# A change to a kernel

A Trainium2 kernel in raw Bass. Each change is traced through the code before it is run; then its result is given, and at the end why.

## The inputs

From the reference program:

~~~python
kernel_name = 'mk_flamingo_gated_d1_seqx_r8_996d9e'
~~~

The reference program's inputs, by name, type and shape:

~~~text
x: float32 [64, 128, 128]
ctx_768: float32 [64, 120, 96]
g_xattn: float32 [1]
g_ffn: float32 [1]
L0_xattn_Wq: float32 [128, 128]
L0_xattn_bq: float32 [128]
L0_xattn_Wk: float32 [96, 128]
L0_xattn_bk: float32 [128]
L0_xattn_Wv: float32 [96, 128]
L0_xattn_bv: float32 [128]
L0_xattn_Wo: float32 [128, 128]
L0_xattn_bo: float32 [128]
L0_ffn_n1_w: float32 [128]
L0_ffn_n2_w: float32 [128]
L0_ffn_wq: float32 [128, 128]
L0_ffn_wk: float32 [128, 128]
L0_ffn_wv: float32 [128, 128]
L0_ffn_wo: float32 [128, 128]
L0_ffn_qn_w: float32 [8]
L0_ffn_kn_w: float32 [8]
L0_ffn_gate_w: float32 [4, 128]
L0_ffn_e0_up: float32 [256, 128]
L0_ffn_e0_down: float32 [128, 256]
L0_ffn_e1_w1: float32 [256, 128]
L0_ffn_e1_w2: float32 [256, 128]
L0_ffn_e1_down: float32 [128, 256]
L0_ffn_e2_l1: float32 [256, 128]
L0_ffn_e2_l2: float32 [256, 256]
L0_ffn_e2_l3: float32 [256, 256]
L0_ffn_e2_l4: float32 [128, 256]
L0_ffn_e3_down: float32 [128, 128]
L0_ffn_e3_up: float32 [256, 128]
L0_ffn_e3_out: float32 [128, 256]
~~~

## The kernel

This version passes the check below. Parts that the changes do not touch are left out, as marked.

~~~python
from contextlib import ExitStack
import numpy as np
import concourse.bass as bass
from concourse import mybir
F32 = mybir.dt.float32
BF16 = mybir.dt.bfloat16
F32R = mybir.dt.float32r
ALU = mybir.AluOpType
ACT = mybir.ActivationFunctionType
AX = mybir.AxisListType
P = 128
SEQS = 64
KV = 120
DC = 96
H = 16
HD = 8
E = 4
HID = 256
KEEP = 32
UP = P - KEEP
G = 4
NG = SEQS // G
TOK = G * P
CT = G * KV
HT = 4
NT = H // HT
VW = HD + 1
SPLIT = 3
HIGH_LOW = {"q": (0, 1, 0), "k": (0, 0, 1)}
LN_EPS = 1e-5
RMS_EPS = 1.1920929e-07
SCALE = float(HD) ** -0.5
MASKED = -1e30
F32_MAX = float(np.finfo(np.float32).max)
WCOLS = [("Wq", P), ("Wk", P), ("Wv", P), ("Wo", P), ("wqk", 2 * P), ("wv", P), ("wo", UP), ("gate", P),
         ("e0_up", HID), ("e1_w1", HID), ("e1_w2", HID), ("e2_l1", HID), ("e2_l2", 2 * HID), ("e2_l3", 2 * HID),
         ("e3_down", P), ("e3_up", HID),
         ("down0", 2 * UP), ("down1", 2 * UP), ("down2", 2 * UP), ("down3", 2 * UP)]
VCOLS = ["bq", "bk", "n1", "n2", "qn", "kn", "gx", "gf"]
ROWS = ["bv", "bo"]
M_FILLS = [("e1_w1", 0), ("e1_w2", 0), ("e1_w1", 1), ("e1_w2", 1), ("e2_l1", 0), ("e2_l1", 1), ("e0_up", 0), ("e0_up", 1),
           ("down", 1), ("e2_l2", 0), ("e2_l2", 1), ("down", 0), ("e3_down", 0), ("e2_l3", 0), ("e2_l3", 1),
           ("e3_up", 0), ("e3_up", 1)]
LATE_FILLS = [("down", 2), ("down", 3)]
HID_AT = {"e1": 0, "e2_l1": 2, "e0_up": 4, "e2_l2": 0, "e3_down": 4, "e2_l3": 6, "e3_up": 8}
DOWN_OF = {0: "e0_up", 1: "e1", 2: "e2_l3", 3: "e3_up"}
RINGS = {"s1": ["s1a", "s1b"], "s2": ["s2a", "s2b"], "x": ["xa", "xb"],
         "x4": ["xa", "xb", "t", "pv"],
         "pvA": ["pv"], "n": ["s1b", "s1a"], "pvB": ["s1a", "pv"], "tA": ["t"], "tB": ["t", "s1b"]}
BANKS = ["s1a", "s1b", "s2a", "s2b", "xa", "xb", "pv", "t"]
S1B_EARLY = 10
def first_scores():
    a, b = ([(p, "s1", (b, c), "s1") for b in range(G) for c in range(NT)] for p in "AB")
    fills = [("M", "fill", f, "x4") for f in M_FILLS]
    between = {
        0: [("M", "squares", 0, None)],
        1: [("B", "v", 0, "x4"), ("M", "norm", 0, None), ("B", "qT", 0, "x4")],
        2: [("B", "kT", 0, "x4")],
        3: [("M", "xfT", 0, "x4")],
        4: [("M", "copy", 0, None), ("B", "copy", 0, None), ("M", "logits", 0, "x4"), fills.pop(0), fills.pop(0)],
        5: [fills.pop(0), fills.pop(0), ("M", "gates", 0, None)],
        6: [fills.pop(0)],
        7: [fills.pop(0), ("M", "gates", 1, None)],
        8: [("A", "v", 0, "x4"), ("M", "gates", 2, None)],
        9: [fills.pop(0), ("M", "gates", 3, None)],
        10: [fills.pop(0), ("M", "gates", 4, None)],
        11: [fills.pop(0), ("B", "norm", 0, None), ("A", "base", 0, None)],
    }
    for i in range(12, len(a)):
        between[i] = [fills.pop(0)]
    s = []
    for i, tile in enumerate(a):
        s += [tile] + between[i]
    s += [("A", "mT", 0, "x4"), ("N", "load", 0, None)]
    left = S1B_EARLY
    for i, fill in enumerate(fills):
        n = left // (len(fills) - i)
        s += [fill] + b[S1B_EARLY - left:S1B_EARLY - left + n]
        left -= n
    return s
def second_scores():
    tiles = [(p, b, c) for p in "AB" for b in range(G) for c in range(NT)]
    left = [("B", "s1", (b, c), "s1") for b in range(G) for c in range(NT)][S1B_EARLY:]
    later = {i: [tile] for i, tile in enumerate(left)}
    later[len(left)] = [("B", "mT", 0, "x")]
    later[5].append(("N", "stats", 0, None))
    later[9] = [("N", "norm", 0, None)]
    later[12] = [("N", "xT", 0, "n")]
    later[14] = [("N", "q", 0, "n")]
    later[16] = [("N", "k", 0, "n")]
    later[17] = [("N", "stacks", 0, None)]
    for i, (p, b, c) in enumerate(tiles):
        later.setdefault(i + 2, []).append((p, "pv", (b, c), "pv" + p if c == NT - 1 else None))
        if c == NT - 1:
            later.setdefault(i + 4, []).append((p, "oT", b, "t" + p))
            late = p == "A" and b < G - 1
            later.setdefault(i + 5 + late, []).append((p, "nT", b, "x"))
            later.setdefault(i + 6 + late, []).append((p, "wo", b, "x"))
    n = G * NT + 5
    later[n + 1].append(("A", "stats", 0, None))
    later[n + 4].append(("A", "norm", 0, None))
    later[n + 6].append(("A", "hT", 0, "x"))
    for b in range(G):
        later[n + 7 + b].append(("A", "qk", b, "x"))
    later[n + 10].append(("A", "squares", 0, None))
    later.setdefault(n + 13, []).append(("M", "fill", LATE_FILLS[0], "x"))
    later.setdefault(n + 15, []).append(("A", "sums", 0, None))
    s = []
    for i in range(len(tiles) + 6):
        if i < len(tiles):
            p, b, c = tiles[i]
            s.append((p, "s2", (b, c), "s2"))
        s += later.get(i, [])
    last = s.pop(s.index(("B", "wo", G - 1, "x")))
    s += [("M", "fill", LATE_FILLS[1], "x"), last]
    return s + [("B", "out", 0, None), ("A", "scale", 0, None), ("M", "store", 0, None)]
def schedule_of_a_step():
    return first_scores() + second_scores()
SCHEDULE = schedule_of_a_step()
def bank_of_each_use():
    at, out = dict.fromkeys(RINGS, 0), {}
    for part, work, index, ring in SCHEDULE:
        if ring:
            out[part, work, index] = RINGS[ring][at[ring] % len(RINGS[ring])]
            at[ring] += 1
    return out
BANK = bank_of_each_use()
def uses_before(parts, key=None):
    n = dict.fromkeys(BANKS, 0)
    for part, work, index, ring in SCHEDULE:
        if (part, work, index) == key:
            break
        if ring and part in parts:
            n[BANK[part, work, index]] += 1
    return n
PARTS = "NABM"
RAMP = [(-1, "N"), (0, "NA"), (1, "NAB")]
LOOP = (2, NG - 1)
TAIL = [(NG - 1, "ABM"), (NG, "BM"), (NG + 1, "M")]
class Step:
    def __init__(self, t, parts):
        self.t, self.parts = t, parts
        self.works = [(p, w, i) for p, w, i, _ in SCHEDULE if p in parts]
        self.before = {k: uses_before(parts, k)[BANK[k]] for k in self.works if k in BANK}
        full = uses_before(PARTS)
        self.base = dict.fromkeys(BANKS, 0)
        for t0, p in RAMP + TAIL:
            if parts == PARTS or t0 >= t:
                continue
            for b, n in uses_before(p).items():
                self.base[b] += n
        if parts == PARTS:
            ramp = {b: sum(uses_before(p)[b] for _, p in RAMP) for b in BANKS}
            self.base = {b: t * full[b] + (ramp[b] - LOOP[0] * full[b]) for b in BANKS}
        elif t >= LOOP[1]:
            for b in BANKS:
                self.base[b] += (LOOP[1] - LOOP[0]) * full[b]
    def group(self, part):
        return self.t + 1 - PARTS.index(part)
    def first(self, part):
        return self.parts != PARTS and self.group(part) == 0
    def fills(self, *key):
        return self.base[BANK[key]] + self.before[key] + 1
    def drains(self, sources, fill=None):
        uses = {}
        for key in sources:
            uses[BANK[key]] = max(uses.get(BANK[key], 0), self.before[key] + 1)
        if fill is not None:
            uses[BANK[fill]] = max(uses.get(BANK[fill], 0), self.before[fill])
        pairs = [(bank, self.base[bank] + n) for bank, n in uses.items()]
        return [(bank, n) for bank, n in pairs if not isinstance(n, int) or n > 0]
def run_steps(engine, step):
    for t, parts in RAMP:
        step(Step(t, parts))
    with engine.Fori(*LOOP) as t:
        step(Step(t, PARTS))
    for t, parts in TAIL:
        step(Step(t, parts))
def build(nc, x, ctxT, weights, vcols, rows, out):
    ctx = ExitStack()
    with ctx:
        def sb(name, shape, dt=F32):
            return ctx.enter_context(nc.sbuf_tensor(name, shape, dt))
        def sem(name):
            return ctx.enter_context(nc.semaphore(name))
        psum = {b: ctx.enter_context(nc.psum_tensor(f"ps_{b}", [P, 512], F32)) for b in BANKS}
        filled = {b: sem(f"filled_{b}") for b in BANKS}
        drained = {b: sem(f"drained_{b}") for b in BANKS}
        W = sb("W", [P, sum(n for _, n in WCOLS)])
        at, w = 0, {}
        for name, n in WCOLS:
            w[name] = W[:, at:at + n]
            at += n
        vc = sb("vc", [P, len(VCOLS)])
        col = {n: vc[:, i:i + 1] for i, n in enumerate(VCOLS)}
        rw = sb("rw", [P, len(ROWS) * P])
        bv, bo = rw[:, 0:P], rw[:, P:2 * P]
        tg = sb("tg", [P, 2])
        gx, gf = tg[:, 0:1], tg[:, 1:2]
        qns = sb("qns", [P, 1])
        gxbo = sb("gxbo", [P, P])
        identf = sb("identf", [P, P])
        identb = sb("identb", [P, P], BF16)
# ... lines 204 to 208 left out
        xt, xn, x1, xy, x2, ym = (sb(n, [P, G, P]) for n in ("xt", "xn", "x1", "xy", "x2", "ym"))
        hb = sb("hb", [P, G, P])
        ctT = sb("ctT", [DC, CT])
        xnT, xfT = (sb(n, [P, TOK]) for n in ("xnT", "xfT"))
# ... lines 213 to 216 left out
        scratch = {p + o: nc.dram_tensor(f"scratch_{p}{o}", [P * SPLIT, TOK], F32, kind="Internal").ap() for p in "AB" for o in "qk"}
# ... lines 218 to 222 left out
        V = {p: sb("V" + p, [P, G, H, VW]) for p in "AB"}
# ... lines 224 to 226 left out
        qk = sb("qk", [P, G, 2 * P])
# ... lines 228 to 231 left out
        sq = sb("sq", [P, G, 2 * P])
# ... lines 233 to 241 left out
        hs, hr = sb("hs", [P, 2 * H * G]), sb("hr", [P, 2 * H * G])
        ssM, msM, rM = sb("ssM", [P, G]), sb("msM", [P, G]), sb("rM", [P, G])
        lg = sb("lg", [P, 8, G, E])
        sm = sb("sm", [P, 5, G])
        cmp = sb("cmp", [P, 2, G, E, E])
        gates = sb("gates", [P, G, E])
        const_loaded = sem("const_loaded")
        setup_dve, setup_pool, setup_act = sem("setup_dve"), sem("setup_pool"), sem("setup_act")
        setup_pool_chain = sem("setup_pool_chain")
        x_loaded, ctx_loaded, stored = sem("x_loaded"), sem("ctx_loaded"), sem("stored")
        kd_loaded = {p: sem("kd_loaded" + p) for p in "AB"}
        stacks_loaded = {p: sem("stacks_loaded" + p) for p in "AB"}
        m_loaded = {p: sem("m_loaded" + p) for p in "AB"}
        cast_ready = {p: sem("cast_ready" + p) for p in "AB"}
# ... lines 256 to 259 left out
        x2_ready, sq_ready, hs_ready, root_ready, hr_ready, qk_ready = (sem(n) for n in ("x2_ready", "sq_ready", "hs_ready", "root_ready", "hr_ready", "qk_ready"))
# ... lines 261 to 264 left out
        GROUP_KD, GROUP_STACKS, GROUP_M, USE_STORED = 16 * H, 16 * 2 * HT, 16 * HT, 16 * SPLIT
        def uses_of_split(st, part):
            g = st.group(part)
            if part == "N":
                return 0 if st.first("N") else 2 * g - 1
            return min(2 * g + 2, 2 * NG - 1) if isinstance(g, int) else 2 * g + 2
        SETUP_DVE, SETUP_POOL, SETUP_ACT = 1, 1, 1
        GATE_STEPS = 16
        block = ctx.enter_context(nc.Block())
        @block.sync
        def _(sp):
            sp.dma_start(W[:], weights).then_inc(const_loaded, 16)
            sp.dma_start(vc[:], vcols).then_inc(const_loaded, 16)
            sp.dma_start(rw[:], rows).then_inc(const_loaded, 16)
            def store_split(st, part, to, o):
                g = st.group(part)
                if not st.first(part):
                    sp.wait_ge(stacks_loaded[to], g * GROUP_STACKS)
                key = (part, {"N": o, "B": o + "T"}[part], 0)
                sp.wait_ge(drained[BANK[key]], st.fills(*key))
                width = G * keys[to] if o == "k" else TOK
                rows3 = scratch[to + o].rearrange("(p s) t -> p s t", s=SPLIT)
                for s in range(SPLIT):
                    sp.dma_start(rows3[:, s, 0:width], split[o][:, HIGH_LOW[o][s], 0:width].bitcast(F32)).then_inc(split_stored[o], 16)
            def load_stacks(st, part, to):
                n = uses_of_split(st, part)
                sp.wait_ge(split_stored["q"], n * USE_STORED + USE_STORED)
                sp.wait_ge(split_stored["k"], n * USE_STORED + USE_STORED)
                rows = HD * SPLIT
                for j in range(HT):
                    at = slice(32 * j, 32 * j + rows)
                    q, k = (scratch[to + o].rearrange("(c j r) t -> j r c t", j=HT, r=rows)[j] for o in "qk")
                    sp.dma_start(qd[to][at, j, :, :].bitcast(F32), q).then_inc(stacks_loaded[to], 16)
                    sp.dma_start(kst[to][at, :, :].bitcast(F32), k[:, :, 0:G * keys[to]]).then_inc(stacks_loaded[to], 16)
            def load_block_diagonal_keys(st, part, to):
                sp.wait_ge(cast_ready[to], st.group(part) * 2 + 2)
                for h in range(H):
                    r = slice(h * HD, h * HD + HD)
                    sp.dma_start(kd[to][r, h, :], kTb[to][r, :]).then_inc(kd_loaded[to], 16)
            def step(st):
                for part, work, index in st.works:
                    g = st.group(part)
                    if (part, work) == ("N", "load"):
                        if not st.first("N"):
                            sp.wait_ge(xn_ready, g)
                            sp.wait_ge(x1_base, g)
                        sp.dma_start(xt[:], x[bass.ds(g * G, G), :, :].rearrange("b t d -> t b d")).then_inc(x_loaded, 16)
                        sp.dma_start(ctT[:], ctxT[:, bass.ds(g * CT, CT)]).then_inc(ctx_loaded, 16)
                    elif (part, work) == ("N", "k"):
                        load_block_diagonal_keys(st, "N", "A")
                        store_split(st, "N", "A", "q")
                        store_split(st, "N", "A", "k")
                        if st.parts == "N":
                            load_stacks(st, "N", "A")
                    elif (part, work) == ("N", "stacks") and st.parts != "N":
                        sp.wait_ge(filled[BANK["A", "s2", (G - 1, NT - 1)]], st.fills("A", "s2", (G - 1, NT - 1)))
                        load_stacks(st, "N", "A")
                    elif (part, work) == ("B", "kT"):
                        load_block_diagonal_keys(st, "B", "B")
                        store_split(st, "B", "B", "q")
                        store_split(st, "B", "B", "k")
                        load_stacks(st, "B", "B")
                    elif work == "mT":
                        sp.wait_ge(drained[BANK[part, "mT", 0]], st.fills(part, "mT", 0))
                        for j in range(HT):
                            row = 32 * j + HD * SPLIT
                            sp.dma_start(qd[part][row:row + 1, j, :, :].rearrange("p c (b q) -> p (c b) q", b=G).bitcast(F32),
                                         mTr[part][j * NT * G:(j + 1) * NT * G, :].bitcast(F32)).then_inc(m_loaded[part], 16)
            sp.wait_ge(setup_pool, SETUP_POOL)
            sp.wait_ge(setup_dve, SETUP_DVE)
            run_steps(sp, step)
        @block.gpsimd
        def _(pool):
            chain = [0]
            def link(ins):
                chain[0] += 1
                ins.then_inc(setup_pool_chain, 1)
                pool.wait_ge(setup_pool_chain, chain[0])
# ... lines 343 to 354 left out
            link(pool.memset(one[:], 1.0))
            link(pool.memset(lower[:], 0.0))
            for e in range(E):
                if e:
                    link(pool.memset(lower[:, e * E:e * E + e], 1.0))
            pool.wait_ge(setup_act, SETUP_ACT)
            link(pool.tensor_tensor(gxbo[:], bo, gx.to_broadcast([P, P]), ALU.mult))
            pool.memset(V["A"][:, :, :, HD:VW], 1.0)
            link(pool.memset(V["B"][:, :, :, HD:VW], 1.0))
            pool.memset(rB[:], 0.0).then_inc(setup_pool, 1)
            pool.wait_ge(setup_pool, 1)
            ones = one[:].rearrange("p (a b) -> p a b", a=1).to_broadcast([P, G, P])
            def step(st):
                for part, work, index in st.works:
                    g = st.group(part)
                    if (part, work) == ("N", "norm"):
                        pool.wait_ge(a_stats, g * 3 + 3)
                        pool.tensor_tensor(rsA[:], veA[:], neg_half[:], ALU.pow).then_inc(a_rstd, 1)
                    elif (part, work) == ("M", "squares"):
                        pool.wait_ge(y_ready, g + 1)
                        pool.tensor_tensor(sqM, x2[:], x2[:], ALU.mult).then_inc(m_sq, 1)
                    elif (part, work) == ("M", "copy"):
                        if not st.first("M"):
                            pool.wait_ge(stored, g * 16)
                        pool.tensor_tensor(ym[:], xy[:], ones, ALU.mult).then_inc(y_copied, 1)
                    elif (part, work) == ("M", "norm"):
                        pool.wait_ge(m_ms, g * 2 + 2)
                        pool.tensor_tensor(rM[:], msM[:], neg_half[:], ALU.pow).then_inc(m_r, 1)
                    elif (part, work) == ("B", "copy"):
                        pool.wait_ge(b_stats, g * 3 + 3)
                        if not st.first("B"):
                            pool.wait_ge(y_copied, g)
                        pool.tensor_tensor(xy[:], x1[:], ones, ALU.mult).then_inc(x1_copied, 1)
                    elif (part, work) == ("A", "stats"):
                        pool.wait_ge(b_stats, g * 3 + 3)
                        pool.tensor_tensor(rB[:, 0], veB[:], neg_half[:], ALU.pow).then_inc(b_pow, 1)
                        pool.wait_ge(b_pow, g * 5 + 1)
                        pool.tensor_tensor(rB[:, 1], rB[:, 0], rB[:, 0], ALU.mult).then_inc(b_pow, 1)
                        pool.wait_ge(b_pow, g * 5 + 2)
                        pool.tensor_tensor(rB[:, 2], rB[:, 1], mvB[:, :, 1], ALU.mult).then_inc(b_pow, 1)
                        pool.wait_ge(b_pow, g * 5 + 3)
                        pool.tensor_tensor(rB[:, 3], rB[:, 2], rms_eps[:], ALU.add).then_inc(b_pow, 1)
                        pool.wait_ge(b_pow, g * 5 + 4)
                        pool.tensor_tensor(rB[:, 4], rB[:, 3], neg_half[:], ALU.pow).then_inc(b_pow, 1)
                        pool.wait_ge(b_pow, g * 5 + 5)
                        pool.tensor_tensor(rB[:, 5], rB[:, 4], rB[:, 0], ALU.mult).then_inc(b_rs, 1)
                    elif (part, work) == ("A", "base"):
                        if not st.first("A"):
                            pool.wait_ge(x2_ready, g)
                            pool.wait_ge(x1_copied, g)
                        pool.wait_ge(x_loaded, g * 16 + 16)
                        pool.tensor_tensor(x1[:], xt[:], gxbo[:].rearrange("p (a d) -> p a d", a=1).to_broadcast([P, G, P]),
                                           ALU.add).then_inc(x1_base, 1)
                    elif (part, work) == ("A", "squares"):
                        for bank, n in st.drains([("A", "qk", b) for b in range(G)]):
                            pool.wait_ge(drained[bank], n)
                        pool.tensor_tensor(sq[:], qk[:], qk[:], ALU.mult).then_inc(sq_ready, 1)
                    elif (part, work) == ("M", "store"):
                        for bank, n in st.drains([("M", "fill", ("down", e)) for e in range(E)]):
                            pool.wait_ge(drained[bank], n)
                        pool.dma_start(out[bass.ds(g * G, G), :, :].rearrange("b t d -> t b d"), ym[:]).then_inc(stored, 16)
            run_steps(pool, step)
            pool.wait_ge(stored, NG * 16)
        @block.scalar
        def _(act):
            act.wait_ge(const_loaded, 48)
            nc.scalar.activation(tg[:], vc[:, len(VCOLS) - 2:len(VCOLS)], ACT.Tanh).then_inc(setup_act, 1)
            act.wait_ge(setup_dve, SETUP_DVE)
            def queries_or_keys(st, part, to, o, **affine):
                key = (part, {"N": o, "B": o + "T"}[part], 0)
                width = G * keys[to] if o == "k" else TOK
                bank = psum[BANK[key]][:, 0:width]
                act.wait_ge(filled[BANK[key]], st.fills(*key))
                nc.scalar.activation((qTb if o == "q" else kTb)[to][:], bank, ACT.Identity, **affine).then_inc(cast_ready[to], 1)
                n = uses_of_split(st, part)
                if not isinstance(n, int) or n > 0:
                    act.wait_ge(split_stored[o], n * USE_STORED)
                nc.scalar.activation(split[o][:, 0, 0:width], bank, ACT.Identity, **affine).then_inc(high_ready[o], 1)
            def step(st):
                for part, work, index in st.works:
# ... lines 435 to 437 left out
                    if (part, work) == ("N", "xT"):
                        act.wait_ge(full, st.fills(*key))
                        nc.scalar.activation(xnT[:], bank[:], ACT.Copy).then_inc(done, 1)
                    elif (part, work) == ("N", "q"):
                        queries_or_keys(st, "N", "A", "q", bias=col["bq"])
                    elif (part, work) == ("N", "k"):
                        queries_or_keys(st, "N", "A", "k", bias=col["bk"])
                    elif (part, work) == ("M", "norm"):
                        act.wait_ge(m_r, g + 1)
                        for b in range(G):
                            ins = nc.scalar.activation(xf[:, b, :], x2[:, b, :], ACT.Copy, scale=rM[:, b:b + 1])
                        ins.then_inc(xf_ready, 1)
                    elif (part, work) == ("M", "xfT"):
                        act.wait_ge(full, st.fills(*key))
                        nc.scalar.activation(xfT[:], bank[:], ACT.Identity, scale=col["n2"]).then_inc(done, 1)
                    elif (part, work) == ("A", "hT"):
                        act.wait_ge(full, st.fills(*key))
                        nc.scalar.activation(hT[:], bank[:], ACT.Identity, scale=col["n1"]).then_inc(done, 1)
                    elif (part, work) == ("A", "qk"):
                        act.wait_ge(full, st.fills(*key))
                        nc.scalar.activation(qk[:, index, :], bank[:, 0:2 * P], ACT.Copy).then_inc(done, 1)
                    elif (part, work) == ("B", "v"):
                        act.wait_ge(full, st.fills(*key))
                        nc.scalar.activation(V["B"][:, :, :, 0:HD].rearrange("p b h d -> p (b h) d"),
                                             bank[:].rearrange("p (n d) -> p n d", d=HD), ACT.Copy).then_inc(done, 1)
                    elif (part, work) == ("A", "sums"):
                        act.wait_ge(hs_ready, g * 2 + 2)
                        nc.scalar.activation(hr[:], hs[:], ACT.Sqrt).then_inc(root_ready, 1)
                    elif (part, work) == ("B", "qT"):
                        queries_or_keys(st, "B", "B", "q", scale=qns[:])
# ... lines 468 to 500 left out
        def _(dve):
            def statistics(src, stats_of, mv, ve, stats, g):
                for b in range(G):
                    ins = nc.vector.bn_stats(stats_of[:, b, :], src[:, b, :])
                ins.then_inc(stats, 1)
                dve.wait_ge(stats, g * 3 + 1)
                nc.vector.memset(sm[:, 4, 3:4], 0.0)
                for b in range(G):
                    ins = nc.vector.bn_aggr(mv[:, b, :], stats_of[:, b, :])
                ins.then_inc(stats, 1)
                dve.wait_ge(stats, g * 3 + 2)
                nc.vector.tensor_scalar(ve[:], mv[:, :, 1], LN_EPS, None, ALU.add).then_inc(stats, 1)
            def low_part(st, part, to, o, affine, scalar):
                key = (part, {"N": o, "B": o + "T"}[part], 0)
                width = G * keys[to] if o == "k" else TOK
                dve.wait_ge(high_ready[o], uses_of_split(st, part) + 1)
                nc.vector.scalar_tensor_tensor(out=split[o][:, 1, 0:width], in0=psum[BANK[key]][:, 0:width], scalar=scalar,
                                               in1=split[o][:, 0, 0:width].bitcast(F32), op0=affine, op1=ALU.subtract)\
                    .then_inc(drained[BANK[key]], 1)
            def step(st):
                for part, work, index in st.works:
# ... lines 522 to 550 left out
                    elif (part, work) == ("M", "squares"):
                        dve.wait_ge(m_sq, g + 1)
                        nc.vector.tensor_reduce(ssM[:], sqM, AX.X, ALU.add).then_inc(m_ms, 1)
                        dve.wait_ge(m_ms, g * 2 + 1)
                        nc.vector.tensor_scalar(msM[:], ssM[:], 1.0 / P, RMS_EPS, ALU.mult, ALU.add).then_inc(m_ms, 1)
                    elif (part, work) in (("N", "q"), ("N", "k")):
                        low_part(st, "N", "A", work, ALU.add, col["b" + work])
                    elif (part, work) in (("B", "qT"), ("B", "kT")):
                        low_part(st, "B", "B", work[0], ALU.mult, qns[:] if work == "qT" else col["kn"])
                    elif (part, work) == ("A", "v"):
                        dve.wait_ge(full, st.fills(*key))
                        for b in range(G):
                            ins = nc.vector.tensor_tensor(
                                V["A"][0:KV, b, :, 0:HD], bank[0:KV, b * P:(b + 1) * P].rearrange("p (h d) -> p h d", h=H),
                                bv[0:KV, :].rearrange("p (h d) -> p h d", h=H), ALU.add)
                        ins.then_inc(done, 1)
                    elif (part, work) == ("A", "sums"):
                        dve.wait_ge(sq_ready, g + 1)
                        nc.vector.tensor_reduce(hs[:], sq[:].rearrange("p b (h d) -> p (b h) d", d=HD), AX.X, ALU.add)\
                            .then_inc(hs_ready, 1)
                        dve.wait_ge(hs_ready, g * 2 + 1)
                        nc.vector.tensor_scalar(hs[:], hs[:], 1.0 / HD, RMS_EPS, ALU.mult, ALU.add).then_inc(hs_ready, 1)
                    elif (part, work) == ("A", "scale"):
                        dve.wait_ge(root_ready, g + 1)
                        nc.vector.reciprocal(hr[:], hr[:]).then_inc(hr_ready, 1)
                        dve.wait_ge(hr_ready, g + 1)
                        nc.vector.tensor_tensor(
                            qk[:].rearrange("p b (h d) -> p (b h) d", d=HD), qk[:].rearrange("p b (h d) -> p (b h) d", d=HD),
                            hr[:].rearrange("p (n a) -> p n a", a=1).to_broadcast([P, 2 * H * G, HD]), ALU.mult)\
                            .then_inc(qk_ready, 1)
                    elif (part, work) == ("M", "logits"):
                        logits = bank[:].rearrange("p (b e) -> p b e", b=G)[:, :, 0:E]
                        dve.wait_ge(full, st.fills(*key))
                        nc.vector.tensor_scalar(lg[:, 0], logits, 0.0, F32_MAX, ALU.max, ALU.min)
                        nc.vector.tensor_scalar(lg[:, 1], logits, 0.0, -F32_MAX, ALU.min, ALU.max).then_inc(done, 1)
                    elif (part, work) == ("M", "gates"):
                        choose_experts(st, g, index)
                    elif work == "s1":
                        b, c = index
                        k = keys[part]
                        dve.wait_ge(full, st.fills(*key))
                        nc.vector.tensor_reduce(mneg[part][:, :, c, b],
                                                bank[:, 0:HT * k].rearrange("p (h k) -> p h k", h=HT),
                                                AX.X, ALU.max, negate=True).then_inc(done, 1)
                    elif work == "fill" and index[0] == "e1_w2":
# ... lines 596 to 601 left out
                        nc.vector.scalar_tensor_tensor(out=tu, in0=th, scalar=1.0, in1=psum[u][:],
                                                       op0=ALU.add, op1=ALU.mult).then_inc(drained[u], 1)
                        dve.wait_ge(drained[u], st.fills("M", "fill", ("e1_w1", c)))
                        dve.wait_ge(full, st.fills(*key))
                        nc.vector.scalar_tensor_tensor(out=hid[:, HID_AT["e1"] + c, :], in0=tu, scalar=0.5, in1=bank[:],
                                                       op0=ALU.mult, op1=ALU.mult).then_inc(done, 1)
                    elif work == "fill" and index[0] == "down":
                        e = index[1]
                        order = [f for f in M_FILLS if f[0] == "down"] + LATE_FILLS
                        n = order.index(index)
                        if n == 0:
                            dve.wait_ge(y_copied, g + 1)
                        else:
                            for b, v in st.drains([("M", "fill", order[n - 1])]):
                                dve.wait_ge(drained[b], v)
                        dve.wait_ge(full, st.fills(*key))
                        for b in range(G):
                            ins = nc.vector.scalar_tensor_tensor(
                                out=ym[:, b, KEEP:P], in0=bank[:, b * UP:(b + 1) * UP], scalar=gates[:, b, e:e + 1],
                                in1=ym[:, b, KEEP:P], op0=ALU.mult, op1=ALU.add)
                        ins.then_inc(done, 1)
                    elif work == "oT":
                        dve.wait_ge(full, st.fills(*key))
                        v = bank[:].rearrange("p (h e) -> p h e", h=H)
                        nc.vector.reciprocal(rden[:].rearrange("p (h a) -> p h a", a=1), v[:, :, HD:VW]).then_inc(rden_ready[part], 1)
                        dve.wait_ge(rden_ready[part], g * G + index + 1)
                        nc.vector.tensor_tensor(on[:].rearrange("p (h d) -> p h d", h=H), v[:, :, 0:HD],
# ... lines 629 to 648 left out
                def link(ins):
                    ins.then_inc(gate_step, 1)
                    n[0] += 1
                    dve.wait_ge(gate_step, g * GATE_STEPS + n[0])
                def over_experts(a):
                    return a.rearrange("p (b a) -> p b a", a=1).to_broadcast([P, G, E])
# ... lines 655 to 691 left out
            for p in "AB":
                nc.vector.memset(mpad[p][:], 0.0)
            nc.vector.memset(psum["pv"][:], 0.0)
            dve.wait_ge(const_loaded, 48)
            dve.wait_ge(setup_act, SETUP_ACT)
            dve.wait_ge(setup_pool, SETUP_POOL)
            nc.vector.tensor_scalar(qns[:], col["qn"], SCALE, None, ALU.mult).then_inc(setup_dve, 1)
            dve.wait_ge(setup_dve, 1)
            run_steps(dve, step)
        @block.tensor
        def _(pe):
            pe.wait_ge(setup_dve, SETUP_DVE)
            mm = nc.tensor.matmul
            def transposes(st, key, of, n, sources=()):
                for b, v in st.drains(sources, key):
                    pe.wait_ge(drained[b], v)
                for b in range(n):
                    ins = nc.tensor.transpose(psum[BANK[key]][:, b * P:(b + 1) * P], of(b), identf[:])
                ins.then_inc(filled[BANK[key]], 1)
            def step(st):
                for part, work, index in st.works:
# ... lines 713 to 715 left out
                    if (part, work) == ("N", "xT"):
                        pe.wait_ge(xn_ready, g + 1)
                        transposes(st, key, lambda b: xn[:, b, :], G)
                    elif (part, work) == ("N", "q"):
                        for b, v in st.drains([("N", "xT", 0)], key):
                            pe.wait_ge(drained[b], v)
                        mm(bank[:], w["Wq"], xnT[:], start=True, stop=True).then_inc(done, 1)
                    elif (part, work) == ("N", "k"):
                        pe.wait_ge(ctx_loaded, g * 16 + 16)
                        for b, v in st.drains([], key):
                            pe.wait_ge(drained[b], v)
                        mm(bank[:, 0:CT], w["Wk"][0:DC, :], ctT[:], start=True, stop=True).then_inc(done, 1)
                    elif (part, work) == ("A", "v"):
                        for b, v in st.drains([], key):
                            pe.wait_ge(drained[b], v)
                        for b in range(G):
                            ins = mm(bank[0:KV, b * P:(b + 1) * P], ctT[:, b * KV:(b + 1) * KV], w["Wv"][0:DC, :],
                                     start=True, stop=True)
                        ins.then_inc(done, 1)
                    elif (part, work) == ("M", "xfT"):
                        pe.wait_ge(xf_ready, g + 1)
                        transposes(st, key, lambda b: xf[:, b, :], G)
                    elif (part, work) == ("M", "logits"):
                        for b, v in st.drains([("M", "xfT", 0)], key):
                            pe.wait_ge(drained[b], v)
                        for b in range(G):
                            ins = mm(bank[:, b * P:(b + 1) * P], xfT[:, b * P:(b + 1) * P], w["gate"], start=True, stop=True)
# ... lines 743 to 778 left out
                    elif work == "s2":
# ... lines 780 to 784 left out
                        for bk, v in st.drains([], key):
                            pe.wait_ge(drained[bk], v)
                        o = bank[0:k, :].rearrange("p (h q) -> p h q", h=HT)
                        ins = mm(o, kst[part][:, c, b * k:(b + 1) * k], qd[part][:, :, c, b * P:(b + 1) * P],
# ... lines 789 to 791 left out
                                     start=False, stop=True)
                        ins.then_inc(done, 1)
                    elif work == "pv":
                        b, c = index
                        k = keys[part]
                        last = (part, "pv", (b, NT - 1))
                        sources = [(part, "s2", index)] + ([(part, "v", 0)] if index == (0, 0) else [])
                        for bk, v in st.drains(sources, last if c == 0 else None):
                            pe.wait_ge(drained[bk], v)
                        for j in range(HT):
                            ins = mm(psum[BANK[last]][32 * j:32 * j + VW, c * P:(c + 1) * P], V[part][0:k, b, c * HT + j, :],
                                     probs[0:k, c, j * P:(j + 1) * P], start=True, stop=True)
                        if c == NT - 1:
                            ins.then_inc(filled[BANK[last]], 1)
                    elif work == "oT":
                        transposes(st, key, lambda c: oT[:, c * P:(c + 1) * P], NT, [(part, "pv", (index, NT - 1))])
                    elif work == "nT":
                        transposes(st, key, lambda c: on[:], 1, [(part, "oT", index)])
                    elif work == "wo":
                        for b, v in st.drains([(part, "nT", index)], key):
                            pe.wait_ge(drained[b], v)
                        n = P if part == "A" else UP
                        mm(bank[:, 0:n], onT[:], w["Wo"] if part == "A" else w["wo"], start=True, stop=True).then_inc(done, 1)
                    elif work == "fill" and index[0] == "down":
                        h = DOWN_OF[index[1]]
                        sources = [("M", "fill", ("e1_w2" if h == "e1" else h, k)) for k in range(2)]
                        for b, v in st.drains(sources, key):
                            pe.wait_ge(drained[b], v)
                        for b in range(G):
                            for k in range(2):
                                ins = mm(bank[:, b * UP:(b + 1) * UP], hid[:, HID_AT[h] + k, b * P:(b + 1) * P],
                                         w[f"down{index[1]}"][:, k * UP:(k + 1) * UP], start=k == 0, stop=k == 1)
                        ins.then_inc(done, 1)
                    elif work == "fill" and index[0] in ("e2_l2", "e2_l3", "e3_up"):
# ... lines 826 to 828 left out
                        for b, v in st.drains([("M", "fill", (h, k)) for k in chunks], key):
                            pe.wait_ge(drained[b], v)
                        for k in chunks:
                            ins = mm(bank[:], w[name][:, k * HID + c * P:k * HID + (c + 1) * P], hid[:, HID_AT[h] + k, :],
# ... lines 833 to 840 left out
def kernel(**inputs):
# ... lines 842 to 847 left out
    def wide(m):
        out = _np.zeros((P, m.shape[1]), m.dtype)
        out[:m.shape[0]] = m
        return out
    def chunks(m):
        return _np.concatenate([m[:P], m[P:]], axis=1)
    parts = {"Wq": a["Wq"], "Wk": wide(a["Wk"]), "Wv": wide(a["Wv"]), "Wo": a["Wo"],
             "wqk": _np.concatenate([f["wq"].T, f["wk"].T], axis=1), "wv": f["wv"].T, "wo": f["wo"].T[:, KEEP:],
             "gate": wide(f["gate_w"]).T, "e0_up": f["e0_up"].T, "e1_w1": f["e1_w1"].T, "e1_w2": f["e1_w2"].T,
             "e2_l1": f["e2_l1"].T, "e2_l2": chunks(f["e2_l2"].T), "e2_l3": chunks(f["e2_l3"].T),
             "e3_down": f["e3_down"].T, "e3_up": f["e3_up"].T,
             "down0": chunks(f["e0_down"].T[:, KEEP:]), "down1": chunks(f["e1_down"].T[:, KEEP:]),
             "down2": chunks(f["e2_l4"].T[:, KEEP:]), "down3": chunks(f["e3_out"].T[:, KEEP:])}
    cols = {"bq": a["bq"], "bk": a["bk"], "n1": f["n1_w"], "n2": f["n2_w"], "qn": _np.tile(f["qn_w"], H),
            "kn": _np.tile(f["kn_w"], H), "gx": _np.repeat(i["g_xattn"], P), "gf": _np.repeat(i["g_ffn"], P)}
    arrays = {
        "x": _np.ascontiguousarray(i["x"]),
        "ctxT": _np.ascontiguousarray(i["ctx_768"].reshape(SEQS * KV, DC).T),
        "weights": _np.ascontiguousarray(_np.concatenate([parts[n] for n, _ in WCOLS], axis=1)),
        "vcols": _np.ascontiguousarray(_np.stack([cols[n] for n in VCOLS], axis=1)),
# ... lines 868 to 870 left out
    args = [nc.dram_tensor(f"in_{n}", v.shape, mybir.dt.from_np(v.dtype), kind="ExternalInput").ap() for n, v in arrays.items()]
    o = nc.dram_tensor("out_x", (SEQS, P, P), F32, kind="ExternalOutput").ap()
# ... lines 873 to 876 left out
~~~

## The check

Each version is built for the chip and then run in the instruction-level simulator with its race detector on. The run must end, and the outputs must be finite and agree with the reference within bounds. A version can fail by a data race, a semaphore race, a deadlock, NaN or inf, wrong values, a read of memory that it has not written, or a refusal by the build. The simulator fills memory that was never written with NaN and refuses most reads of bytes that still belong to an earlier tile.

## Change 1, to the kernel above

~~~diff
--- before.py
+++ after.py
@@ -36,8 +36,8 @@
          ("e0_up", HID), ("e1_w1", HID), ("e1_w2", HID), ("e2_l1", HID), ("e2_l2", 2 * HID), ("e2_l3", 2 * HID),
          ("e3_down", P), ("e3_up", HID),
          ("down0", 2 * UP), ("down1", 2 * UP), ("down2", 2 * UP), ("down3", 2 * UP)]
-VCOLS = ["bq", "bk", "n1", "n2", "qn", "kn", "gx", "gf"]
-ROWS = ["bv", "bo"]
+VCOLS = ["bv", "bq", "bk", "n1", "n2", "qn", "kn", "gx", "gf"]
+ROWS = ["bo"]
 M_FILLS = [("e1_w1", 0), ("e1_w2", 0), ("e1_w1", 1), ("e1_w2", 1), ("e2_l1", 0), ("e2_l1", 1), ("e0_up", 0), ("e0_up", 1),
            ("down", 1), ("e2_l2", 0), ("e2_l2", 1), ("down", 0), ("e3_down", 0), ("e2_l3", 0), ("e2_l3", 1),
            ("e3_up", 0), ("e3_up", 1)]
@@ -53,18 +53,18 @@
     a, b = ([(p, "s1", (b, c), "s1") for b in range(G) for c in range(NT)] for p in "AB")
     fills = [("M", "fill", f, "x4") for f in M_FILLS]
     between = {
-        0: [("M", "squares", 0, None)],
-        1: [("B", "v", 0, "x4"), ("M", "norm", 0, None), ("B", "qT", 0, "x4")],
-        2: [("B", "kT", 0, "x4")],
-        3: [("M", "xfT", 0, "x4")],
-        4: [("M", "copy", 0, None), ("B", "copy", 0, None), ("M", "logits", 0, "x4"), fills.pop(0), fills.pop(0)],
+        0: [("M", "squares", 0, None), ("L", "fill", LATE_FILLS[0], "x4")],
+        1: [("B", "v", 0, "x4"), ("B", "qT", 0, "x4")],
+        2: [("B", "kT", 0, "x4"), ("M", "norm", 0, None), ("L", "fill", LATE_FILLS[1], "x4")],
+        3: [("M", "xfT", 0, "x4"), ("L", "store", 0, None)],
+        4: [("B", "norm", 0, None), ("M", "logits", 0, "x4"), fills.pop(0), fills.pop(0)],
         5: [fills.pop(0), fills.pop(0), ("M", "gates", 0, None)],
         6: [fills.pop(0)],
         7: [fills.pop(0), ("M", "gates", 1, None)],
-        8: [("A", "v", 0, "x4"), ("M", "gates", 2, None)],
+        8: [("M", "gates", 2, None)],
         9: [fills.pop(0), ("M", "gates", 3, None)],
-        10: [fills.pop(0), ("M", "gates", 4, None)],
-        11: [fills.pop(0), ("B", "norm", 0, None), ("A", "base", 0, None)],
+        10: [fills.pop(0), ("M", "gates", 4, None), ("M", "copy", 0, None), ("B", "copy", 0, None)],
+        11: [fills.pop(0), ("A", "base", 0, None)],
     }
     for i in range(12, len(a)):
         between[i] = [fills.pop(0)]
@@ -103,7 +103,7 @@
     for b in range(G):
         later[n + 7 + b].append(("A", "qk", b, "x"))
     later[n + 10].append(("A", "squares", 0, None))
-    later.setdefault(n + 13, []).append(("M", "fill", LATE_FILLS[0], "x"))
+    later.setdefault(n + 14, []).append(("N", "v", 0, "x"))
     later.setdefault(n + 15, []).append(("A", "sums", 0, None))
     s = []
     for i in range(len(tiles) + 6):
@@ -111,9 +111,7 @@
             p, b, c = tiles[i]
             s.append((p, "s2", (b, c), "s2"))
         s += later.get(i, [])
-    last = s.pop(s.index(("B", "wo", G - 1, "x")))
-    s += [("M", "fill", LATE_FILLS[1], "x"), last]
-    return s + [("B", "out", 0, None), ("A", "scale", 0, None), ("M", "store", 0, None)]
+    return s + [("B", "out", 0, None), ("A", "scale", 0, None)]
 def schedule_of_a_step():
     return first_scores() + second_scores()
 SCHEDULE = schedule_of_a_step()
@@ -133,10 +131,10 @@
         if ring and part in parts:
             n[BANK[part, work, index]] += 1
     return n
-PARTS = "NABM"
-RAMP = [(-1, "N"), (0, "NA"), (1, "NAB")]
-LOOP = (2, NG - 1)
-TAIL = [(NG - 1, "ABM"), (NG, "BM"), (NG + 1, "M")]
+PARTS = "NABML"
+RAMP = [(-1, "N"), (0, "NA"), (1, "NAB"), (2, "NABM")]
+LOOP = (3, NG - 1)
+TAIL = [(NG - 1, "ABML"), (NG, "BML"), (NG + 1, "ML"), (NG + 2, "L")]
 class Step:
     def __init__(self, t, parts):
         self.t, self.parts = t, parts
@@ -194,7 +192,7 @@
         vc = sb("vc", [P, len(VCOLS)])
         col = {n: vc[:, i:i + 1] for i, n in enumerate(VCOLS)}
         rw = sb("rw", [P, len(ROWS) * P])
-        bv, bo = rw[:, 0:P], rw[:, P:2 * P]
+        bo = rw[:]
         tg = sb("tg", [P, 2])
         gx, gf = tg[:, 0:1], tg[:, 1:2]
         qns = sb("qns", [P, 1])
@@ -246,6 +244,7 @@
         cmp = sb("cmp", [P, 2, G, E, E])
         gates = sb("gates", [P, G, E])
         const_loaded = sem("const_loaded")
+        setup_pe, bias_ready = sem("setup_pe"), sem("bias_ready")
         setup_dve, setup_pool, setup_act = sem("setup_dve"), sem("setup_pool"), sem("setup_act")
         setup_pool_chain = sem("setup_pool_chain")
         x_loaded, ctx_loaded, stored = sem("x_loaded"), sem("ctx_loaded"), sem("stored")
@@ -310,6 +309,9 @@
                             sp.wait_ge(x1_base, g)
                         sp.dma_start(xt[:], x[bass.ds(g * G, G), :, :].rearrange("b t d -> t b d")).then_inc(x_loaded, 16)
                         sp.dma_start(ctT[:], ctxT[:, bass.ds(g * CT, CT)]).then_inc(ctx_loaded, 16)
+                    elif (part, work) == ("L", "store"):
+                        sp.wait_ge(drained[BANK["L", "fill", LATE_FILLS[1]]], st.fills("L", "fill", LATE_FILLS[1]))
+                        sp.dma_start(out[bass.ds(g * G, G), :, :].rearrange("b t d -> t b d"), ym[:]).then_inc(stored, 16)
                     elif (part, work) == ("N", "k"):
                         load_block_diagonal_keys(st, "N", "A")
                         store_split(st, "N", "A", "q")
@@ -333,6 +335,7 @@
             sp.wait_ge(setup_pool, SETUP_POOL)
             sp.wait_ge(setup_dve, SETUP_DVE)
             run_steps(sp, step)
+            sp.wait_ge(stored, NG * 16)
         @block.gpsimd
         def _(pool):
             chain = [0]
@@ -358,11 +361,11 @@
                 if e:
                     link(pool.memset(lower[:, e * E:e * E + e], 1.0))
             pool.wait_ge(setup_act, SETUP_ACT)
-            link(pool.tensor_tensor(gxbo[:], bo, gx.to_broadcast([P, P]), ALU.mult))
             pool.memset(V["A"][:, :, :, HD:VW], 1.0)
             link(pool.memset(V["B"][:, :, :, HD:VW], 1.0))
             pool.memset(rB[:], 0.0).then_inc(setup_pool, 1)
             pool.wait_ge(setup_pool, 1)
+            pool.wait_ge(bias_ready, 2)
             ones = one[:].rearrange("p (a b) -> p a b", a=1).to_broadcast([P, G, P])
             def step(st):
                 for part, work, index in st.works:
@@ -409,12 +412,7 @@
                         for bank, n in st.drains([("A", "qk", b) for b in range(G)]):
                             pool.wait_ge(drained[bank], n)
                         pool.tensor_tensor(sq[:], qk[:], qk[:], ALU.mult).then_inc(sq_ready, 1)
-                    elif (part, work) == ("M", "store"):
-                        for bank, n in st.drains([("M", "fill", ("down", e)) for e in range(E)]):
-                            pool.wait_ge(drained[bank], n)
-                        pool.dma_start(out[bass.ds(g * G, G), :, :].rearrange("b t d -> t b d"), ym[:]).then_inc(stored, 16)
             run_steps(pool, step)
-            pool.wait_ge(stored, NG * 16)
         @block.scalar
         def _(act):
             act.wait_ge(const_loaded, 48)
@@ -450,6 +448,10 @@
                     elif (part, work) == ("M", "xfT"):
                         act.wait_ge(full, st.fills(*key))
                         nc.scalar.activation(xfT[:], bank[:], ACT.Identity, scale=col["n2"]).then_inc(done, 1)
+                    elif (part, work) == ("N", "v"):
+                        act.wait_ge(full, st.fills(*key))
+                        nc.scalar.activation(V["A"][0:KV, :, :, 0:HD].rearrange("p b h d -> p (b h) d"),
+                                             bank[0:KV, :].rearrange("p (n d) -> p n d", d=HD), ACT.Copy).then_inc(done, 1)
                     elif (part, work) == ("A", "hT"):
                         act.wait_ge(full, st.fills(*key))
                         nc.scalar.activation(hT[:], bank[:], ACT.Identity, scale=col["n1"]).then_inc(done, 1)
@@ -557,27 +559,6 @@
                         low_part(st, "N", "A", work, ALU.add, col["b" + work])
                     elif (part, work) in (("B", "qT"), ("B", "kT")):
                         low_part(st, "B", "B", work[0], ALU.mult, qns[:] if work == "qT" else col["kn"])
-                    elif (part, work) == ("A", "v"):
-                        dve.wait_ge(full, st.fills(*key))
-                        for b in range(G):
-                            ins = nc.vector.tensor_tensor(
-                                V["A"][0:KV, b, :, 0:HD], bank[0:KV, b * P:(b + 1) * P].rearrange("p (h d) -> p h d", h=H),
-                                bv[0:KV, :].rearrange("p (h d) -> p h d", h=H), ALU.add)
-                        ins.then_inc(done, 1)
-                    elif (part, work) == ("A", "sums"):
-                        dve.wait_ge(sq_ready, g + 1)
-                        nc.vector.tensor_reduce(hs[:], sq[:].rearrange("p b (h d) -> p (b h) d", d=HD), AX.X, ALU.add)\
-                            .then_inc(hs_ready, 1)
-                        dve.wait_ge(hs_ready, g * 2 + 1)
-                        nc.vector.tensor_scalar(hs[:], hs[:], 1.0 / HD, RMS_EPS, ALU.mult, ALU.add).then_inc(hs_ready, 1)
-                    elif (part, work) == ("A", "scale"):
-                        dve.wait_ge(root_ready, g + 1)
-                        nc.vector.reciprocal(hr[:], hr[:]).then_inc(hr_ready, 1)
-                        dve.wait_ge(hr_ready, g + 1)
-                        nc.vector.tensor_tensor(
-                            qk[:].rearrange("p b (h d) -> p (b h) d", d=HD), qk[:].rearrange("p b (h d) -> p (b h) d", d=HD),
-                            hr[:].rearrange("p (n a) -> p n a", a=1).to_broadcast([P, 2 * H * G, HD]), ALU.mult)\
-                            .then_inc(qk_ready, 1)
                     elif (part, work) == ("M", "logits"):
                         logits = bank[:].rearrange("p (b e) -> p b e", b=G)[:, :, 0:E]
                         dve.wait_ge(full, st.fills(*key))
@@ -611,8 +592,8 @@
                         n = order.index(index)
                         if n == 0:
                             dve.wait_ge(y_copied, g + 1)
-                        else:
-                            for b, v in st.drains([("M", "fill", order[n - 1])]):
+                        elif index != LATE_FILLS[0]:
+                            for b, v in st.drains([(part, "fill", order[n - 1])]):
                                 dve.wait_ge(drained[b], v)
                         dve.wait_ge(full, st.fills(*key))
                         for b in range(G):
@@ -695,13 +676,19 @@
             dve.wait_ge(const_loaded, 48)
             dve.wait_ge(setup_act, SETUP_ACT)
             dve.wait_ge(setup_pool, SETUP_POOL)
+            dve.wait_ge(setup_pe, 1)
+            nc.vector.tensor_tensor(gxbo[:], psum["t"][:, 0:P], bo, ALU.add).then_inc(bias_ready, 1)
+            dve.wait_ge(bias_ready, 1)
+            nc.vector.tensor_scalar(gxbo[:], gxbo[:], gx, None, ALU.mult).then_inc(bias_ready, 1)
             nc.vector.tensor_scalar(qns[:], col["qn"], SCALE, None, ALU.mult).then_inc(setup_dve, 1)
             dve.wait_ge(setup_dve, 1)
             run_steps(dve, step)
         @block.tensor
         def _(pe):
+            mm = nc.tensor.matmul
+            pe.wait_ge(const_loaded, 48)
+            mm(psum["t"][:, 0:P], col["bv"].to_broadcast([P, P]), w["Wo"], start=True, stop=True).then_inc(setup_pe, 1)
             pe.wait_ge(setup_dve, SETUP_DVE)
-            mm = nc.tensor.matmul
             def transposes(st, key, of, n, sources=()):
                 for b, v in st.drains(sources, key):
                     pe.wait_ge(drained[b], v)
@@ -725,7 +712,7 @@
                         for b, v in st.drains([], key):
                             pe.wait_ge(drained[b], v)
                         mm(bank[:, 0:CT], w["Wk"][0:DC, :], ctT[:], start=True, stop=True).then_inc(done, 1)
-                    elif (part, work) == ("A", "v"):
+                    elif (part, work) == ("N", "v"):
                         for b, v in st.drains([], key):
                             pe.wait_ge(drained[b], v)
                         for b in range(G):
@@ -795,7 +782,7 @@
                         b, c = index
                         k = keys[part]
                         last = (part, "pv", (b, NT - 1))
-                        sources = [(part, "s2", index)] + ([(part, "v", 0)] if index == (0, 0) else [])
+                        sources = [(part, "s2", index)] + ([("B", "v", 0)] if part == "B" and index == (0, 0) else [])
                         for bk, v in st.drains(sources, last if c == 0 else None):
                             pe.wait_ge(drained[bk], v)
                         for j in range(HT):
@@ -814,7 +801,7 @@
                         mm(bank[:, 0:n], onT[:], w["Wo"] if part == "A" else w["wo"], start=True, stop=True).then_inc(done, 1)
                     elif work == "fill" and index[0] == "down":
                         h = DOWN_OF[index[1]]
-                        sources = [("M", "fill", ("e1_w2" if h == "e1" else h, k)) for k in range(2)]
+                        sources = [(part, "fill", ("e1_w2" if h == "e1" else h, k)) for k in range(2) if part == "M"]
                         for b, v in st.drains(sources, key):
                             pe.wait_ge(drained[b], v)
                         for b in range(G):
@@ -858,7 +845,7 @@
              "e3_down": f["e3_down"].T, "e3_up": f["e3_up"].T,
              "down0": chunks(f["e0_down"].T[:, KEEP:]), "down1": chunks(f["e1_down"].T[:, KEEP:]),
              "down2": chunks(f["e2_l4"].T[:, KEEP:]), "down3": chunks(f["e3_out"].T[:, KEEP:])}
-    cols = {"bq": a["bq"], "bk": a["bk"], "n1": f["n1_w"], "n2": f["n2_w"], "qn": _np.tile(f["qn_w"], H),
+    cols = {"bv": a["bv"], "bq": a["bq"], "bk": a["bk"], "n1": f["n1_w"], "n2": f["n2_w"], "qn": _np.tile(f["qn_w"], H),
             "kn": _np.tile(f["kn_w"], H), "gx": _np.repeat(i["g_xattn"], P), "gf": _np.repeat(i["g_ffn"], P)}
     arrays = {
         "x": _np.ascontiguousarray(i["x"]),
~~~

### Trace

1. Hunks in order.
- Tables: `bv` moves from `ROWS` to `VCOLS`.
- `first_scores`: two `("L", "fill", LATE_FILLS[..], "x4")` entries and `("L", "store")` are added; `M norm`, `B norm` and the copies move; `A v` leaves.
- `second_scores`: the two late M fills and `M store` leave, `("N", "v", 0, "x")` arrives, and `B wo` keeps its own place.
- `PARTS` and `TAIL` gain a part L, `RAMP` gains a fourth step, and `LOOP` starts at 3.
- `bo = rw[:]`; new semaphores `setup_pe` and `bias_ready`.
- SP: the L store and the closing `stored` wait arrive.
- Pool: the gxbo product and the M store leave, and a wait on `bias_ready` arrives.
- ACT: `N v` evacuation to `V["A"]` arrives.
- DVE: the branches `("A", "v")`, `("A", "sums")` and `("A", "scale")` leave.
- DVE down fills use `part`; setup forms gxbo from `psum["t"]`.
- PE: a setup matmul on bank t; `N v`; sources of `pv` and of the down fills.
- Host: `cols` gains `bv`.

2. Schedule build. `M_FILLS` has 17 entries; between pops 2+2+1+1+1+1+1 = 9 (indices 4, 5, 6, 7, 9, 10, 11), then indices 12 to 15 pop 4, so 13, with 4 left, as before. `n = G * NT + 5` = 21, so `N v` sits at later[35], and the loop runs to index 37. Both `A squares` (31) and `A sums` (36) are still emitted, and `("A", "scale", 0, None)` is still appended to the returned list. The schedule construction raises nothing in these lines.

3. Steps and groups. `group` = t+1-index, so L has group t-3. RAMP runs t = -1, 0, 1, 2; the loop runs 3 to 14 with L group 0 at t=3; TAIL has 15, 16, 17, 18, and L at t=18 is group 15, the last of 16. Base counts for the loop use LOOP[0]=3 and the sum over four ramp steps, which agrees at t=3: 3*full + ramp - 3*full = ramp. The part sets hold together.

4. Setup. Can the new waits make a cycle? PE waits `const_loaded` 48, issues the matmul into `psum["t"]` and increments `setup_pe`. Pool increments `setup_pool` before `pool.wait_ge(bias_ready, 2)`. DVE waits `setup_pool`, then `setup_pe`, then writes gxbo twice with `dve.wait_ge(bias_ready, 1)` between, which covers the same-engine read after write that the Trainium skill's VectorE page says needs a semaphore. ACT needs only `const_loaded` before `setup_act`. There is no cycle. The stationary operand `col["bv"].to_broadcast([P, P])` gives row sums of bv against Wo in every output partition, a legal shape of 128 columns, fp32 into one bank. The tensor_tensor has one PSUM input and one SBUF input, which is allowed.

5. Can PE refill bank t before DVE has read it? PE waits `setup_dve` next, and that increment is on the DVE instruction after both gxbo writes, the first of which is waited for by `bias_ready` 1. That wait closes it.

6. `N v`: does ACT write `V["A"]` while an earlier `A pv` still reads it? The last `A pv` is at later[17], and `N v` is at later[35] on PE. Matmuls complete in program order by the skill's TensorE page, and ACT waits `full`, incremented by the last `N v` matmul. Closed by `act.wait_ge(full, st.fills(*key))`. The first pv of part A no longer lists `v`; within the next step, the x-ring reuse and the later A work could order it, but whether every read of V is ordered depends on other drains; this is set aside as possible, not shown.

7. ctT: is it overwritten by the next `N load` while `N v` reads? SP in the next step first passes `A mT`'s wait on `drained`, and that PE work follows `N v` in PE order. Closed there.

8. ym and L. `M copy` of group g waits `stored` g*16; the L store of g-1 is earlier in the same step on SP and waits for the drain of the second L fill. The first late fill skips the order wait on the previous down fill, which was in the step before; `M gates` and many DVE instructions lie between, and on DVE one intervening operation was measured to remove staleness. Whether the race detector orders it depends on waits in between, several of which appear on DVE's own drain semaphores. Left as a lesser doubt.

9. Removed DVE blocks. List what left with them.
- `A v`: `done` on its bank; replaced by `N v` on ACT.
- `A sums`: the wait `sq_ready` g+1, the writes of `hs`, and two increments of `hs_ready` per group.
- `A scale`: the wait `root_ready` g+1, the reciprocal of `hr` with `hr_ready`, the in-place scaling of `qk` with `qk_ready`.
The diff adds no line with `hs_ready`, `hr_ready` or `qk_ready` on any engine.

10. Question: does some engine still wait on those? ACT's branch is untouched: `elif (part, work) == ("A", "sums"): act.wait_ge(hs_ready, g * 2 + 2)` then Sqrt from `hs` into `hr`. The work `("A", "sums", 0)` is still in the schedule. At t=-1, parts "N", there is no A work. At t=0, parts "NA", A's group is 0, so ACT waits for `hs_ready` >= 2. Its value is 0.

11. Could an unprinted line increment `hs_ready`? Partly left out: choose_experts, kernel, step. The passing code reached g*2+2 with exactly two increments per group, both in the removed block. Any further increment of `hs_ready` would have let ACT's wait pass too early there, so the count itself shows the removed ones were the only producers.

12. Follow it. ACT stops at t=0 for good. ACT is in-order, so everything after it in program order, for instance `B v`, `B qT` and `N xT` at t=1, never runs. PE, SP, Pool and DVE stop in turn on drains from ACT, and SP's final `stored` wait at 256 is never met. `qk_ready` has also lost its producer.

13. Is anything met before this? The setup and t=-1 were followed without a certain fault; `N v` at t=0 precedes `A sums` and is ordered. `hs` is never read, since the wait blocks it, so no NaN or unwritten read arises there. The doubts of steps 6 and 8 are only possible, and step 8's concerns L, which begins at t=3, beyond the block.

14. Weighing: a wait at t=0 without any producer is certain on every schedule, so the forecast is a hang, with ACT stuck on `hs_ready`.

Verdict before the run: it deadlocks (chance of passing: 2 in 100).

### Result

The version deadlocked.

~~~text
DeadlockException: Deadlock detected!
simulate(): machine quiescent with 29 timeline(s) still parked — deadlock:
  core 0 I-142: parked on SemWait { wait: SyncWait { sync_type: semaphore, id: 133, ant_name: Some("cast_readyB"), wait_mode: sem_ge_imm, wait_value: Some(2), wait_reg: None }, receive_overhead_ns: 0 }
  core 0 I-1977: parked on SemWait { wait: SyncWait { sync_type: semaphore, id: 134, ant_name: Some("high_ready_q"), wait_mode: sem_ge_imm, wait_value: Some(3), wait_reg: None }, receive_overhead_ns: 7 }
  core 0 I-3557: parked on SemWait { wait: SyncWait { sync_type: semaphore, id: 152, ant_name: Some("qk_ready"), wait_mode: sem_ge_imm, wait_value: Some(1), wait_reg: None }, receive_overhead_ns: 12 }
[cut]
~~~

## Trying a fix

Steps 9 to 12 found this fault. The printed part is cut before any `hs_ready` line. `qk_ready` at 1 is a wait for the lost scaling's own increment; `cast_readyB` at 2 and `high_ready_q` at 3 are B's group-0 waits downstream. Both removed DVE branches must return.

~~~diff
--- before.py
+++ after.py
@@ -560,4 +560,18 @@
                     elif (part, work) in (("B", "qT"), ("B", "kT")):
                         low_part(st, "B", "B", work[0], ALU.mult, qns[:] if work == "qT" else col["kn"])
+                    elif (part, work) == ("A", "sums"):
+                        dve.wait_ge(sq_ready, g + 1)
+                        nc.vector.tensor_reduce(hs[:], sq[:].rearrange("p b (h d) -> p (b h) d", d=HD), AX.X, ALU.add)\
+                            .then_inc(hs_ready, 1)
+                        dve.wait_ge(hs_ready, g * 2 + 1)
+                        nc.vector.tensor_scalar(hs[:], hs[:], 1.0 / HD, RMS_EPS, ALU.mult, ALU.add).then_inc(hs_ready, 1)
+                    elif (part, work) == ("A", "scale"):
+                        dve.wait_ge(root_ready, g + 1)
+                        nc.vector.reciprocal(hr[:], hr[:]).then_inc(hr_ready, 1)
+                        dve.wait_ge(hr_ready, g + 1)
+                        nc.vector.tensor_tensor(
+                            qk[:].rearrange("p b (h d) -> p (b h) d", d=HD), qk[:].rearrange("p b (h d) -> p (b h) d", d=HD),
+                            hr[:].rearrange("p (n a) -> p n a", a=1).to_broadcast([P, 2 * H * G, HD]), ALU.mult)\
+                            .then_inc(qk_ready, 1)
                     elif (part, work) == ("M", "logits"):
                         logits = bank[:].rearrange("p (b e) -> p b e", b=G)[:, :, 0:E]
~~~

Per A group the two restored branches give two increments of `hs_ready` and one each of `hr_ready` and `qk_ready`, so the root on ACT and the consumers of `qk` can proceed. The branches touch no PSUM bank and leave the bank counts alone. The remaining risk is a race that the hang hid: the late L fills on `ym`, or the earlier `B norm` beside left-out readers of `x2`. The printed waits seem to order the visible accesses. Chance of passing: 85 in 100.

The patched version passed the check.

The pass confirms that nothing else in the change stops this check; the patched version was not run on a chip. The one hunk restores both branches, so it cures the fault and gives up no other part of the change. The run tested them together, not each alone. The forecast's doubt about `B norm` and `x2` guessed at left-out lines, since that work's body is not printed.

## Why change 1 failed

The deciding rule follows from the code: a wait for at least a count needs increments that add up to it, and a work kept in `SCHEDULE` gives none on an engine whose branch for it is gone. Before the change, the deleted DVE branches supplied what the untouched ACT branch waits for. A chip would hang too: the Trainium skill's page on debugging hangs lists unsatisfiable semaphore waits as a cause.

The trace in hindsight. Step 10 decided it.

Step 8 is false in "`M gates` and many DVE instructions lie between": the gates stand in slots 5 to 10, before `("down", 0)` in slot 14, so no gates work lies between that fill and the next step's slot-0 L fill, though other DVE instructions do.

Step 12 is false in "stop in turn on drains from ACT": none of the three printed waits is on a drain semaphore, and `qk_ready` is raised by the removed DVE branch.

Step 11 inferred past left-out lines; the patched version's pass bears it out. The doubts of steps 6 and 8 concern accesses that the patched version keeps unchanged; its check reported no race, which settles nothing about a chip.

To carry over. When a change deletes an engine's branch for a work that stays in the schedule, list every semaphore that branch incremented and look for waits on them left on any engine, the same one included. Compute the first group's wait value against the increments that remain.
